# A change to a kernel

A Trainium2 kernel in raw Bass. Each change is traced through the code before it is run; then its result is given, and at the end why.

## The inputs

From the reference program:

~~~python
kernel_name = 'mk_adj_resnorm_d4_adj_r2_c87d3d'
~~~

The reference program's inputs, by name, type and shape:

~~~text
x: float32 [128, 64, 384]
adj: float32 [128, 64, 64]
L0_gnn_Wq: float32 [384, 384]
L0_gnn_Wk: float32 [384, 384]
L0_gnn_Wv: float32 [384, 384]
L0_gnn_bv: float32 [384]
L0_gnn_Wo: float32 [384, 384]
L0_gnn_bo: float32 [384]
L1_gnn_Wq: float32 [384, 384]
L1_gnn_bq: float32 [384]
L1_gnn_Wk: float32 [384, 384]
L1_gnn_bk: float32 [384]
L1_gnn_Wv: float32 [384, 384]
L1_gnn_bv: float32 [384]
L1_gnn_beta: float32 []
L2_gnn_Wl: float32 [2, 384, 384]
L2_gnn_bl: float32 [2, 384]
L2_gnn_Ws: float32 [2, 384, 384]
L2_gnn_bs: float32 [2, 384]
L2_gnn_Wr: float32 [2, 384, 384]
L2_gnn_br: float32 [2, 384]
L2_gnn_ln_w: float32 [2, 384]
L2_gnn_ln_b: float32 [2, 384]
L3_gnn_Wq: float32 [384, 384]
L3_gnn_Wk: float32 [384, 384]
L3_gnn_Wv: float32 [384, 384]
L3_gnn_bv: float32 [384]
L3_gnn_Wo: float32 [384, 384]
L3_gnn_bo: float32 [384]
~~~

## The kernel

This version passes the check below. Parts that the changes do not touch are left out, as marked.

~~~python
from contextlib import ExitStack
import concourse.bass as bass
from concourse import mybir
F32 = mybir.dt.float32
F32R = mybir.dt.float32r
ALU = mybir.AluOpType
ACT = mybir.ActivationFunctionType
AX = mybir.AxisListType
P = 128
NODES = 64
D = 384
KT = D // P
HEADS = 12
PAIRS = HEADS // 2
GPU = P // NODES
UNITS = 4
ROWS = P * UNITS
LN_EPS = 1e-5
LN_EPS_INNER = 1e-12
MASKED = -9000000000000000.0
SPLIT = ((0, 0), (1, 0), (0, 1))
def counted(value):
# ... lines 23 to 29 stand in the diff
    with eng.Fori(1, pairs - 1) as pair:
        for par in range(2):
            group(pair * 2 + par, pair, par)
    for par in range(2):
        group(groups - 2 + par, pairs - 1, par)
class Shared:
    def __init__(self, nc, ctx, first_mats):
        def sb(name, shape, dt=F32):
            return ctx.enter_context(nc.sbuf_tensor(name, shape, dt))
        self.ones = sb("ones", [P, P])
        self.ident = sb("ident", [P, P])
        self.pick = sb("pick", [P, P], F32R)
        self.mhalf = sb("mhalf", [P, 1])
        self.epst = sb("epst", [P, 1])
        self.epsi = sb("epsi", [P, 1])
        self.v2 = [sb(f"v2{b}", [P, UNITS * GPU, PAIRS, 64]) for b in range(2)]
        self.k4 = [sb(f"k4{b}", [P, GPU, KT, 4, NODES]) for b in range(2)]
        self.raw = [sb(f"raw{m}", [P, KT, D]) for m in range(4)]
        self.s_raw = [nc.alloc_semaphore(f"s_raw{m}") for m in range(4)]
        self.loads = [0] * 4
        c_const = nc.alloc_semaphore("c_const")
        c_zero = nc.alloc_semaphore("c_zero")
        c_pick = nc.alloc_semaphore("c_pick")
        with nc.Block() as block:
# ... lines 54 to 57 left out
            def _(pool):
                nc.gpsimd.memset(self.ones[:, :], 1.0).then_inc(c_const, 1)
                nc.gpsimd.memset(self.mhalf[:, :], -0.5).then_inc(c_const, 1)
                nc.gpsimd.memset(self.epst[:, :], LN_EPS).then_inc(c_const, 1)
                nc.gpsimd.memset(self.epsi[:, :], LN_EPS_INNER).then_inc(c_const, 1)
                pool.wait_ge(c_const, 4)
                nc.gpsimd.affine_select(out=self.ident[:, :], in_=self.ones[:, :], compare_op=ALU.is_equal, fill=0.0,
                                        base=0, pattern=[[-1, P]], channel_multiplier=1).then_inc(c_const, 1)
                for b in range(2):
                    nc.gpsimd.memset(self.k4[b][:, :, :, :, :], 0.0).then_inc(c_zero, 1)
            @block.vector
            def _(dve):
                nc.vector.memset(self.pick[:, :].bitcast(F32), 0.0).then_inc(c_pick, 1)
                dve.wait_ge(c_pick, 1)
                dve.wait_ge(c_const, 4)
                for row in (0, 32):
                    nc.vector.tensor_copy(self.pick[row:row + 1, :], self.ones[row:row + 1, :]).then_inc(c_const, 1)
                for b in range(2):
                    nc.vector.memset(self.v2[b][:, :, :, :], 0.0).then_inc(c_zero, 1)
    def load(self, sp, mats, free=None):
        for m, mat in enumerate(mats):
            if free:
                free(m)
            sp.dma_start(self.raw[m][:, :, :], mat.rearrange("(t p) n -> p t n", p=P)).then_inc(self.s_raw[m], 16)
            self.loads[m] += 1
class Pass:
    def __init__(self, nc, ctx, tag):
        self.nc, self.ctx, self.tag, self.sems = nc, ctx, tag, []
    def sb(self, name, shape, dt=F32):
        return self.ctx.enter_context(self.nc.sbuf_tensor(f"{self.tag}_{name}", shape, dt))
    def ps(self, name, shape):
        return self.ctx.enter_context(self.nc.psum_tensor(f"{self.tag}_{name}", shape, F32))
    def sem(self, name):
        self.sems.append(self.nc.alloc_semaphore(f"{self.tag}_{name}"))
        return self.sems[-1]
def attention_pass(nc, tag, src, dst, adj, weights, scale, transposed, wo, bv, bo, beta, edge_factor, groups,
                   shared, next_mats):
    units = groups * UNITS
    mats, row_bias_cols = weights
    NM = len(mats)
    src_g = src.rearrange("(i u p) d -> i p u d", u=UNITS, p=P)
    adj_g = adj.rearrange("(i u p) k -> i p u k", u=UNITS, p=P)
    src_u = src.rearrange("(i u p) d -> i u p d", u=UNITS, p=P)
    dst_u = dst.rearrange("(i u p) d -> i u p d", u=UNITS, p=P)
# ... lines 102 to 113 stand in the diff
        xT = [a.sb(f"xT{b}", [P, 2, KT, ROWS], F32R) for b in range(2)]
        edge = [a.sb(f"edge{b}", [P, UNITS, NODES]) for b in range(2)]
        off = a.sb("off", [P, UNITS, NODES])
        sbias = [a.sb(f"sbias{b}", [P, UNITS, NODES]) for b in range(2)]
        qT = [a.sb(f"qT{b}", [P, KT, ROWS]) for b in range(2)]
        kT = [a.sb(f"kT{b}", [P, KT, ROWS]) for b in range(2)]
        v2, k4 = shared.v2, shared.k4
# ... lines 121 to 123 left out
        pT = [a.sb(f"pT{b}", [P, PAIRS, P]) for b in range(2)]
        oT = [a.sb(f"oT{b}", [P, 2, KT, P], F32R if wo else F32) for b in range(2)]
        xr = [a.sb(f"xr{b}", [P, D]) for b in range(2)]
        res = [a.sb(f"res{b}", [P, D]) for b in range(2)]
        ln = [a.sb(f"ln{b}", [P, 10]) for b in range(2)]
        yo = [a.sb(f"yo{b}", [P, D]) for b in range(2)]
        ps_s = a.ps("ps_s", [P, 2 * 512])
        ps_t = a.ps("ps_t", [P, 2 * 512])
        ps_o = a.ps("ps_o", [P, 512])
        ps_y = a.ps("ps_y", [P, 512])
# ... lines 134 to 140 stand in the diff
        s_xr = [a.sem(f"s_xr{b}") for b in range(2)]
        s_out = [a.sem(f"s_out{b}") for b in range(2)]
        pe_x, pe_p, pe_s, pe_t, pe_o, pe_y = (a.sem(x) for x in ("pe_x", "pe_p", "pe_s", "pe_t", "pe_o", "pe_y"))
        act_x, act_qk, act_v, act_e, act_pT, act_o = (
            a.sem(x) for x in ("act_x", "act_qk", "act_v", "act_e", "act_pT", "act_o"))
        dve_x, dve_off, dve_bias, dve_k4, dve_sc, dve_mx, dve_mn, dve_sum, dve_inv, dve_o = (
            a.sem(x) for x in ("dve_x", "dve_off", "dve_bias", "dve_k4", "dve_sc", "dve_mx", "dve_mn",
# ... lines 148 to 157 stand in the diff
        def exists(i, pos):
            return inside(i + (2 if AHEAD[pos][0] == "x" else 1), groups)
        def bank_of(par, pos):
            return ps_p[(par + pos) % 2]
        def user_before(i, pos):
            while True:
                pos -= 2
                if pos < 0:
                    i, pos = i - 1, pos + len(AHEAD)
                if exists(i, pos) or isinstance(i, int) and i < -1:
                    return i, AHEAD[pos]
        block = ctx.enter_context(nc.Block())
# ... lines 170 to 179 stand in the diff
            if beta is not None:
                sp.dma_start(betas[:, :], beta.to_broadcast([P, 1])).then_inc(s_small, 16)
            sp.dma_start(edge[0][:, :, :], adj_g[0]).then_inc(s_edge[0], 16)
# ... lines 183 to 189 stand in the diff
            def group(i, pair, par):
                for s in range(UNITS):
                    n = i * UNITS + s
                    if s == 0 and inside(i + 1, groups):
                        if counted((i - 1) * UNITS + UNITS):
                            sp.wait_ge(dve_sc, (i - 1) * UNITS + UNITS)
                        sp.dma_start(edge[1 - par][:, :, :], adj_g[i + 1]).then_inc(s_edge[1 - par], 16)
                    if s == 0 and inside(i + 2, groups):
                        sp.wait_ge(pe_x, KT * (i + 2))
                        sp.dma_start(xa[:, :, :], src_g[i + 2]).then_inc(s_xa, 16)
                    if counted(n - 1):
# ... lines 201 to 212 stand in the diff
        def _(pool):
            def rstd(n, b):
                if inside(n, units):
                    pool.wait_ge(dve_mv, n + 1)
# ... lines 217 to 222 stand in the diff
                    rstd(n - 2, b)
                    pool.wait_ge(dve_mx, n + 1)
                    if counted(2 * (n - 1)):
                        pool.wait_ge(pe_t, 2 * (n - 1))
# ... lines 227 to 237 stand in the diff
        def _(pe):
            if transposed:
                for m in range(NM):
                    pe.wait_ge(s_raw[m], loaded[m])
                    for t in range(KT):
# ... lines 243 to 245 left out
                        for o in range(KT):
                            last = nc.tensor.transpose(ps_w[step % 4][:, o * P:(o + 1) * P],
                                                       raw[m][:, o, t * P:(t + 1) * P], ident[:, :])
                        last.then_inc(pe_w, 1)
            def rows_T(g, t, bank):
                for u in range(UNITS):
                    last = nc.tensor.transpose(bank[:, u * P:(u + 1) * P], xa[:, u, t * P:(t + 1) * P], ident[:, :])
                last.then_inc(pe_x, 1)
            def ahead(i, par, pos):
                if not exists(i, pos):
                    return
                bank = bank_of(par, pos)
# ... lines 258 to 261 left out
                elif kind == "v":
                    if counted(UNITS * (at + 1) + o + 1):
                        pe.wait_ge(act_v, UNITS * (at + 1) + o + 1)
# ... lines 265 to 268 left out
                if kind == "x":
                    pe.wait_ge(s_xa, 16 * (i + 3))
                    rows_T(i + 2, o, bank)
                    return
                pe.wait_ge(act_x, KT * (i + 2))
# ... lines 274 to 286 stand in the diff
                        for t in range(KT):
                            last = nc.tensor.matmul(bank[:, :], W[m][:, l, t, o * P:(o + 1) * P], rows[:, r, t, :],
                                                    start=c + t == 0, stop=c == 2 and t == KT - 1)
                last.then_inc(pe_p, 1)
            def scores(n, par, s):
                if not inside(n, units):
# ... lines 293 to 296 left out
                for t in range(KT):
                    for g in range(GPU):
                        c = s * P + g * NODES
                        last = nc.tensor.matmul(ps_s[g * NODES:(g + 1) * NODES, t * 256:(t + 1) * 256],
                                                qT[par][:, t, c:c + NODES], k4[s % 2][:, g, t, :, :],
                                                start=True, stop=True)
                last.then_inc(pe_s, 1)
            def probs_T(n, b):
                if not inside(n, units):
                    return
                pe.wait_ge(pool_p, n + 1)
                for h in range(PAIRS):
                    if h in (0, 4):
                        if counted(2 * n - 1 + (h == 4)):
                            pe.wait_ge(act_pT, 2 * n - 1 + (h == 4))
                    last = nc.tensor.transpose(ps_t[:, h * P:(h + 1) * P], pr[b][:, 2 * h:2 * h + 2, :], ident[:, :])
                    if h in (3, 5):
                        last.then_inc(pe_t, 1)
            def values(n, par, s):
# ... lines 316 to 322 stand in the diff
                    if counted(n):
                        pe.wait_ge(dve_o, n)
                for h in range(PAIRS):
                    for g in range(GPU):
                        r = 64 * (h % 2)
                        last = nc.tensor.matmul(ps_o[r:r + 64, (h // 2) * P + g * NODES:(h // 2) * P + (g + 1) * NODES],
                                                v2[par][:, GPU * s + g, h, :], pT[s % 2][:, h, g * NODES:(g + 1) * NODES],
                                                start=True, stop=True)
                last.then_inc(pe_o, 1)
            def output(n, b):
                if not inside(n, units):
                    return
                pe.wait_ge(act_o, n + 1)
                if counted(n):
                    pe.wait_ge(dve_res, n)
                if wo:
# ... lines 339 to 346 stand in the diff
                last.then_inc(pe_y, 1)
            pe.wait_ge(s_xa, 16)
            pe.wait_ge(dve_w, steps)
            for t in range(KT):
                if t == 2:
# ... lines 352 to 358 left out
            def group(i, pair, par):
# ... lines 360 to 369 left out
            over_groups(pe, groups, group)
# ... lines 371 to 374 left out
        def _(act):
            for step in range(steps):
                m, t = divmod(step, KT)
                if transposed:
                    act.wait_ge(pe_w, step + 1)
                    nc.scalar.activation(W[m][:, 0, t, :], ps_w[step % 4][:, :D], ACT.Copy).then_inc(act_w, 1)
# ... lines 381 to 392 stand in the diff
            def taken(g, gpar, idx, bank):
# ... lines 394 to 402 stand in the diff
                            act.wait_ge(dve_k4, UNITS * (g - 1))
                    out = (qT, kT)[m][gpar][:, o, :]
                    if row_bias_cols:
                        i = nc.scalar.activation(out, bank[:, :], ACT.Identity, bias=qkb[:, m, o:o + 1])
                    else:
                        i = nc.scalar.activation(out, bank[:, :], ACT.Copy)
                    i.then_inc(act_qk, 1)
                else:
# ... lines 411 to 413 left out
                    for g2 in range(GPU):
                        for odd in range(2):
                            got = bank[g2 * NODES:(g2 + 1) * NODES, :D].rearrange("p (h o d) -> p h o d", o=2, d=32)
                            i = nc.scalar.activation(v2[gpar][64 * odd:64 * odd + 64, GPU * u + g2, :, 32 * odd:32 * odd + 32],
                                                     got[:, :, odd, :], ACT.Copy)
                    i.then_inc(act_v, 1)
# ... lines 420 to 433 left out
            def probs_T(n, b):
                if not inside(n, units):
                    return
                for half, (lo, hi) in enumerate(((0, 4), (4, 6))):
                    act.wait_ge(pe_t, 2 * n + half + 1)
                    if counted(n - 1):
                        act.wait_ge(pe_o, n - 1)
                    nc.scalar.activation(pT[b][:, lo:hi, :], ps_t[:, lo * P:hi * P].rearrange("p (h q) -> p h q", q=P),
                                         ACT.Copy).then_inc(act_pT, 1)
            def exp(n, b):
                act.wait_ge(pool_sub, n + 1)
                nc.scalar.activation(pr[b][:, :, :], pr[b][:, :, :], ACT.Exp).then_inc(act_e, 1)
            def values(n, b):
                if not inside(n, units):
# ... lines 448 to 454 left out
                nc.scalar.activation(oT[b][:, 0, :, :], ps_o[:, :D].rearrange("p (t q) -> p t q", q=P),
                                     ACT.Copy).then_inc(act_o, 1)
            def group(i, pair, par):
# ... lines 458 to 465 left out
                    if not BETWEEN[s][0]:
                        exp(n, s % 2)
                    fill(i, par, s, 2)
            over_groups(act, groups, group)
            probs_T(units - 1, 1)
# ... lines 471 to 489 stand in the diff
                                        ALU.subtract).then_inc(dve_x, 1)
            def fill(i, par, s):
                for chunk in BETWEEN[s]:
                    for pos in chunk:
                        kind, t = AHEAD[pos]
                        if kind == "x" and exists(i, pos):
                            rows_T(i + 2, par, t, bank_of(par, pos))
            def edges(g, pair, gpar):
                if not inside(g, groups):
                    return
                dve.wait_ge(s_edge[gpar], 16 * (pair + 1))
                if beta is not None:
# ... lines 502 to 504 left out
                    nc.vector.scalar_tensor_tensor(out=sbias[gpar][:, :, :], in0=edge[gpar][:, :, :], scalar=betas[:, 0:1],
                                                   in1=off[:, :, :], op0=ALU.mult, op1=ALU.add).then_inc(dve_bias, 1)
                else:
                    nc.vector.tensor_scalar(sbias[gpar][:, :, :], edge[gpar][:, :, :], edge_factor, 0.0, ALU.mult, ALU.add).then_inc(dve_bias, 1)
            def spread(n, i, par, s):
                if not inside(n, units):
# ... lines 511 to 514 left out
                for j in range(4):
                    q = slice(32 * j, 32 * j + 32)
                    got = kT[par][q, :, s * P:(s + 1) * P].rearrange("p t (g k) -> p g t k", g=GPU)
                    last = nc.vector.tensor_copy(k4[s % 2][q, :, :, j, :], got)
                last.then_inc(dve_k4, 1)
            def softmax_max(n, par, s):
# ... lines 521 to 523 left out
                if counted(n - 1):
                    dve.wait_ge(pool_sub, n - 1)
                nc.vector.scalar_tensor_tensor(
                    out=sc[b][:, :, :], in0=ps_s[:, :HEADS * NODES].rearrange("p (h k) -> p h k", k=NODES), scalar=scale,
                    in1=sbias[par][:, s, :].unsqueeze(1).to_broadcast([P, HEADS, NODES]), op0=ALU.mult, op1=ALU.add,
                ).then_inc(dve_sc, 1)
                dve.wait_ge(dve_sc, n + 1)
                if counted(n - 1):
                    dve.wait_ge(pool_p, n - 1)
# ... lines 533 to 535 left out
            def softmax_sum(n, s):
                b = s % 2
                dve.wait_ge(act_e, n + 1)
                nc.vector.tensor_reduce(st[b][:, 2, :], pr[b][:, :, :], AX.X, ALU.add).then_inc(dve_sum, 1)
# ... lines 540 to 553 left out
            def low_part(n, b):
                if not inside(n, units) or not wo:
                    return
                dve.wait_ge(act_o, n + 1)
                nc.vector.tensor_tensor(oT[b][:, 1, :, :], ps_o[:, :D].rearrange("p (t q) -> p t q", q=P),
                                        oT[b][:, 0, :, :].bitcast(F32), ALU.subtract).then_inc(dve_o, 1)
            def residual(n, count, b):
# ... lines 561 to 571 stand in the diff
                if not inside(n, units):
                    return
                dve.wait_ge(pool_rs, n + 1)
                dve.wait_ge(dve_mv, n + 1)
                if counted(16 * count):
                    dve.wait_ge(s_out[b], 16 * count)
                nc.vector.tensor_scalar(yo[b][:, :], res[b][:, :], ln[b][:, 6:7], ln[b][:, 9:10], ALU.subtract,
                                        ALU.mult).then_inc(dve_y, 1)
            if row_bias_cols or beta is not None:
                dve.wait_ge(s_small, 16 * n_small)
# ... lines 582 to 590 left out
            def group(i, pair, par):
                ni[0] = i
                for s in range(UNITS):
                    n = i * UNITS + s
                    count = pair * 4 + 2 * par + s // 2 - 1
                    residual(n - 2, count, s % 2)
                    softmax_max(n, par, s)
                    normed(n - 2, count, s % 2)
# ... lines 599 to 602 left out
                    if s == 2:
                        edges(i + 1, pair + (1 if par else 0), 1 - par)
# ... lines 605 to 607 left out
            over_groups(dve, groups, group)
# ... lines 609 to 614 left out
def digcn_pass(nc, tag, src, dst, adj, mats, row_biases, ln_scale, ln_shift, residual_src, groups, shared,
               next_mats):
    units = groups * UNITS
# ... lines 618 to 621 left out
    ends = residual_src is not None
    if ends:
        res_u = residual_src.rearrange("(i u p) d -> i u p d", u=UNITS, p=P)
    with ExitStack() as ctx:
        a = Pass(nc, ctx, tag)
        W = [a.sb(f"w{m}", [P, 2, KT, D], F32R) for m in range(3)]
        ident, ones, pick, raw, s_raw = shared.ident, shared.ones, shared.pick, shared.raw, shared.s_raw
        mhalf, epst, epsi = shared.mhalf, shared.epst, shared.epsi
        loaded = [16 * n for n in shared.loads]
        brow = a.sb("brow", [P, 3, D])
        bround = a.sb("bround", [P, 3, D], F32R)
        bias = a.sb("bias", [P, 3, D], F32R)
        gain = a.sb("gain", [P, D])
        shift = a.sb("shift", [P, D])
        after = a.sb("after", [P, P])
        before = a.sb("before", [P, P])
        same = a.sb("same", [P, NODES])
# ... lines 639 to 641 left out
        half = a.sb("half", [P, UNITS, NODES])
# ... lines 643 to 660 left out
        xr = [a.sb(f"xr{b}", [P, D]) for b in range(2)]
# ... lines 662 to 669 left out
        s_edge = [a.sem(f"s_edge{b}") for b in range(2)]
        s_xr = [a.sem(f"s_xr{b}") for b in range(2)]
        s_out = [a.sem(f"s_out{b}") for b in range(2)]
        s_small, s_xa, c_zero, c_row, c_mask = (a.sem(x) for x in ("s_small", "s_xa", "c_zero", "c_row", "c_mask"))
        pe_w, act_w, dve_w = a.sem("pe_w"), a.sem("act_w"), a.sem("dve_w")
        pe_x, pe_h, pe_u, pe_a, pe_c = (a.sem(x) for x in ("pe_x", "pe_h", "pe_u", "pe_a", "pe_c"))
        act_x, act_h, act_half, act_e, act_a, act_y = (
            a.sem(x) for x in ("act_x", "act_h", "act_half", "act_e", "act_a", "act_y"))
        dve_x, dve_h, dve_u, dve_mx, dve_sum, dve_inv, dve_dsum, dve_deps, dve_rs, dve_attn, dve_wide, dve_dg, dve_part = (
            a.sem(x) for x in ("dve_x", "dve_h", "dve_u", "dve_mx", "dve_sum", "dve_inv", "dve_dsum", "dve_deps",
                               "dve_rs", "dve_attn", "dve_wide", "dve_dg", "dve_part"))
        dve_c, dve_bn, dve_mv, dve_g, dve_o, dve_r, dve_bn2, dve_mv2, dve_y = (
            a.sem(x) for x in ("dve_c", "dve_bn", "dve_mv", "dve_g", "dve_o", "dve_r", "dve_bn2", "dve_mv2", "dve_y"))
        pool_sub, pool_p, pool_d, pool_pick, pool_a, pool_ve, pool_rs, pool_ve2, pool_rs2 = (
            a.sem(x) for x in ("pool_sub", "pool_p", "pool_d", "pool_pick", "pool_a", "pool_ve", "pool_rs", "pool_ve2", "pool_rs2"))
        n_small = 3 * 2 + 2
        steps = 3 * KT
        zeros = 2
        masks = 3
        rows_ready = 3 * 2
# ... lines 690 to 692 left out
        def _(sp):
            sp.dma_start(xa[:, :, :], src_g[0]).then_inc(s_xa, 16)
            sp.dma_start(edge[0][:, :, :], adj_g[0]).then_inc(s_edge[0], 16)
            for j, b in enumerate(row_biases):
                for row in (0, 32):
                    sp.dma_start(brow[row:row + 1, j, :], b).then_inc(s_small, 16)
            sp.dma_start(gain[:, :], ln_scale.to_broadcast([P, D])).then_inc(s_small, 16)
            sp.dma_start(shift[:, :], ln_shift.to_broadcast([P, D])).then_inc(s_small, 16)
            sp.wait_ge(pe_x, KT)
            sp.dma_start(xa[:, :, :], src_g[1]).then_inc(s_xa, 16)
            shared.load(sp, next_mats, lambda m: sp.wait_ge(dve_w, KT * min(m + 1, 3)))
            def store(n, i, s):
                if inside(n, units):
                    sp.wait_ge(dve_y if ends else act_y, n + 1)
                    sp.dma_start(dst_u[i, s], yo[s % 2][:, :]).then_inc(s_out[s % 2], 16)
            def group(i, pair, par):
                for s in range(UNITS):
                    n = i * UNITS + s
                    if s == 1 and inside(i + 1, groups):
# ... lines 712 to 714 left out
                    if s == 1 and inside(i + 2, groups):
                        sp.wait_ge(pe_x, KT * (i + 2))
                        sp.dma_start(xa[:, :, :], src_g[i + 2]).then_inc(s_xa, 16)
                    if ends:
                        if counted(n - 1):
                            sp.wait_ge(dve_r, n - 1)
                        sp.dma_start(xr[s % 2][:, :], res_u[i, s]).then_inc(s_xr[s % 2], 16)
                    if s >= 2:
                        store(n - 2, i, s - 2)
                    else:
                        store(n - 2, i - 1, s + 2)
            over_groups(sp, groups, group)
            store(units - 2, groups - 1, 2)
            store(units - 1, groups - 1, 3)
# ... lines 729 to 731 left out
        def _(pool):
            nc.gpsimd.affine_select(out=after[:, :], in_=ones[:, :], compare_op=ALU.is_gt, fill=0.0,
                                    base=0, pattern=[[-1, P]], channel_multiplier=1).then_inc(c_mask, 1)
            nc.gpsimd.affine_select(out=before[:, :], in_=ones[:, :], compare_op=ALU.is_gt, fill=0.0,
                                    base=0, pattern=[[1, P]], channel_multiplier=-1).then_inc(c_mask, 1)
            nc.gpsimd.tensor_tensor(same[:, :], ident[:, 0:NODES], ident[:, NODES:P], ALU.add).then_inc(c_mask, 1)
            def attention(g, gpar, step):
                if not inside(g, groups):
                    return
                if step == 0:
                    pool.wait_ge(dve_mx, g + 1)
                    nc.gpsimd.tensor_tensor(u1[:, :, :], u0[:, :, :], st[:, 0, :].unsqueeze(2).to_broadcast([P, UNITS, NODES]),
                                            ALU.subtract).then_inc(pool_sub, 1)
                elif step == 1:
                    pool.wait_ge(dve_inv, g + 1)
                    nc.gpsimd.tensor_tensor(u3[:, :, :], u2[:, :, :], st[:, 2, :].unsqueeze(2).to_broadcast([P, UNITS, NODES]),
                                            ALU.mult).then_inc(pool_p, 1)
                    pool.wait_ge(pool_p, g + 1)
                    pool.wait_ge(s_edge[gpar], 16 * (gpair(g, gpar) + 1))
                    nc.gpsimd.tensor_tensor(u4[:, :, :], u3[:, :, :], edge[gpar][:, :, :], ALU.mult).then_inc(pool_d, 1)
                elif step == 2:
                    pool.wait_ge(dve_attn, g + 1)
                    pool.wait_ge(c_mask, masks)
                    nc.gpsimd.tensor_tensor(u6[:, :, :], u5[:, :, :], same[:, :].unsqueeze(1).to_broadcast([P, UNITS, NODES]),
                                            ALU.mult).then_inc(pool_pick, 1)
                else:
                    for m in range(2):
                        pool.wait_ge(act_a, 2 * g + m + 1)
                        nc.gpsimd.tensor_tensor(aT[gpar][:, m, 1, :, :], part[m][:, :, :],
                                                aT[gpar][:, m, 0, :, :].bitcast(F32), ALU.subtract).then_inc(pool_a, 1)
# ... lines 762 to 764 left out
            def rstd(n, b, eps, at, ready, ve, rs):
                if inside(n, units):
                    pool.wait_ge(ready, n + 1)
                    nc.gpsimd.tensor_tensor(ln[b][:, at + 2:at + 3], ln[b][:, at + 1:at + 2], eps[:, :], ALU.add).then_inc(ve, 1)
                    pool.wait_ge(ve, n + 1)
                    nc.gpsimd.tensor_tensor(ln[b][:, at + 3:at + 4], ln[b][:, at + 2:at + 3], mhalf[:, :], ALU.pow).then_inc(rs, 1)
            for step in range(4):
                attention(0, 0, step)
            def group(i, pair, par):
                pi[0] = pair
                for s in range(UNITS):
                    n = i * UNITS + s
                    if ends:
                        rstd(n - 2, s % 2, epst, 16, dve_mv2, pool_ve2, pool_rs2)
                    rstd(n - 1, (s - 1) % 2, epsi, 6, dve_mv, pool_ve, pool_rs)
                    for step in ((), (0,), (1, 2), (3,))[s]:
                        attention(i + 1, 1 - par, step)
            over_groups(pool, groups, group)
            rstd(units - 1, 1, epsi, 6, dve_mv, pool_ve, pool_rs)
            if ends:
                rstd(units - 2, 0, epst, 16, dve_mv2, pool_ve2, pool_rs2)
                rstd(units - 1, 1, epst, 16, dve_mv2, pool_ve2, pool_rs2)
        @block.tensor
        def _(pe):
            for m in range(3):
                pe.wait_ge(s_raw[m], loaded[m])
                for t in range(KT):
# ... lines 792 to 794 left out
                    for o in range(KT):
                        last = nc.tensor.transpose(ps_w[step % 4][:, o * P:(o + 1) * P],
                                                   raw[m][:, o, t * P:(t + 1) * P], ident[:, :])
                    last.then_inc(pe_w, 1)
            def rows_T(g, tiles=range(KT)):
                if not inside(g, groups):
                    return
                pe.wait_ge(s_xa, 16 * (g + 1))
                for t in tiles:
                    if counted(KT * g + t):
                        pe.wait_ge(dve_x, KT * g + t)
                    for u in range(UNITS):
                        last = nc.tensor.transpose(ps_x[:, u * P:(u + 1) * P], xa[:, u, t * P:(t + 1) * P], ident[:, :])
                    last.then_inc(pe_x, 1)
            def products(g, gpar):
                if not inside(g, groups):
# ... lines 811 to 815 left out
                for u in range(UNITS):
                    q = slice(u * P, (u + 1) * P)
                    for c in range(2):
                        for t in range(KT):
                            last = nc.tensor.matmul(ps_u[:, u * 256:(u + 1) * 256], hT[gpar][:, c, t, q],
                                                    hT[gpar][:, :, t, q], start=c + t == 0, stop=c == 1 and t == KT - 1)
                last.then_inc(pe_u, 1)
            def attention_T(g):
                if not inside(g, groups):
# ... lines 825 to 828 left out
                for u in range(UNITS):
                    last = nc.tensor.transpose(ps_a[:, u * P:(u + 1) * P], wide[:, u, :], ident[:, :])
                last.then_inc(pe_a, 1)
            def project(n, gpar, s, m):
# ... lines 833 to 838 left out
                for c, (l, r) in enumerate(SPLIT):
                    for t in range(KT):
                        nc.tensor.matmul(ps_h[m][:, :D], hT[gpar][:, l, t, s * P:(s + 1) * P], W[m][:, r, t, :],
                                         start=c + t == 0, stop=False)
                nc.tensor.matmul(ps_h[m][:, :D], pick[:, :], bias[:, m, :], start=False, stop=True).then_inc(pe_h, 1)
            def context(n, gpar, s):
                if not inside(n, units):
# ... lines 846 to 853 left out
                for m in range(2):
                    for c, (l, r) in enumerate(SPLIT):
                        last = nc.tensor.matmul(ps_c[:, :D], aT[gpar][:, m, l, s, :], hp[s % 2][:, m, r, :],
                                                start=m + c == 0, stop=m == 1 and c == 2)
                last.then_inc(pe_c, 1)
            ga = [0]
            pe.wait_ge(act_w, steps)
            pe.wait_ge(dve_w, steps)
            rows_T(0)
            products(0, 0)
            pe.wait_ge(c_zero, zeros)
            attention_T(0)
            pe.wait_ge(c_row, rows_ready)
            def group(i, pair, par):
# ... lines 868 to 885 left out
            over_groups(pe, groups, group)
# ... lines 887 to 889 left out
        def _(act):
            for step in range(steps):
                m, t = divmod(step, KT)
                act.wait_ge(pe_w, step + 1)
                nc.scalar.activation(W[m][:, 0, t, :], ps_w[step % 4][:, :D], ACT.Copy).then_inc(act_w, 1)
            act.wait_ge(s_small, 16 * n_small)
            act.wait_ge(c_zero, zeros)
            for j in range(3):
                nc.scalar.activation(bias[0:1, j, :], brow[0:1, j, :], ACT.Copy).then_inc(c_row, 1)
                nc.scalar.activation(bround[32:33, j, :], brow[32:33, j, :], ACT.Copy).then_inc(act_w, 1)
            def rows_T(g, gpar, tiles=range(KT)):
                if not inside(g, groups):
                    return
                for t in tiles:
                    act.wait_ge(pe_x, KT * g + t + 1)
                    nc.scalar.activation(hT[gpar][:, 0, t, :], ps_x[:, :], ACT.Copy).then_inc(act_x, 1)
            def attention(g, gpar, step):
                if not inside(g, groups):
                    return
                if step == 0:
# ... lines 910 to 912 left out
                    for b in range(GPU):
                        q = slice(b * NODES, (b + 1) * NODES)
                        nc.scalar.activation(half[q, :, :], ps_u[q, :].rearrange("p (u c) -> p u c", u=UNITS)[
                            :, :, P + b * NODES:P + (b + 1) * NODES], ACT.Copy).then_inc(act_half, 1)
                elif step == 1:
                    act.wait_ge(pool_sub, g + 1)
                    nc.scalar.activation(u2[:, :, :], u1[:, :, :], ACT.Exp, scale=float(D) ** -0.5).then_inc(act_e, 1)
                else:
                    for m in range(2):
                        act.wait_ge(dve_part, 2 * g + m + 1)
                        nc.scalar.activation(aT[gpar][:, m, 0, :, :], part[m][:, :, :], ACT.Copy).then_inc(act_a, 1)
            def left_right(n, b, m):
# ... lines 925 to 927 left out
                nc.scalar.activation(hp[b][:, m, 0, :], ps_h[m][:, :D], ACT.Copy).then_inc(act_h, 1)
            def relu(n, count, b):
                if inside(n, units) and not ends:
                    act.wait_ge(dve_o, n + 1)
                    if counted(16 * count):
                        act.wait_ge(s_out[b], 16 * count)
# ... lines 934 to 937 left out
            def group(i, pair, par):
                for s in range(UNITS):
# ... lines 940 to 948 left out
                    relu(n - 2, pair * 4 + 2 * par + s // 2 - 1, b)
# ... lines 950 to 953 left out
                    nc.scalar.activation(hs[b][:, :], ps_h[SELF][:, :D], ACT.Copy, scale=diag[par][:, s:s + 1]).then_inc(act_h, 1)
# ... lines 955 to 958 left out
            over_groups(act, groups, group)
# ... lines 960 to 962 left out
        def _(dve):
            nc.vector.memset(bias[:, :, :].bitcast(F32), 0.0).then_inc(c_zero, 1)
            nc.vector.memset(wide[:, :, :], 0.0).then_inc(c_zero, 1)
            for step in range(steps):
                m, t = divmod(step, KT)
                dve.wait_ge(act_w, step + 1)
                nc.vector.tensor_tensor(W[m][:, 1, t, :], ps_w[step % 4][:, :D], W[m][:, 0, t, :].bitcast(F32),
                                        ALU.subtract).then_inc(dve_w, 1)
            dve.wait_ge(act_w, steps + 3)
            dve.wait_ge(s_small, 16 * n_small)
            for j in range(3):
                nc.vector.tensor_tensor(bias[32:33, j, :], brow[32:33, j, :], bround[32:33, j, :].bitcast(F32),
                                        ALU.subtract).then_inc(c_row, 1)
            dve.wait_ge(c_mask, masks)
            def rows_T(g, gpar, tiles=range(KT)):
                if not inside(g, groups):
                    return
                for t in tiles:
                    dve.wait_ge(act_x, KT * g + t + 1)
                    nc.vector.tensor_tensor(hT[gpar][:, 1, t, :], ps_x[:, :], hT[gpar][:, 0, t, :].bitcast(F32),
                                            ALU.subtract).then_inc(dve_x, 1)
            def attention(g, gpar, step):
                if not inside(g, groups):
                    return
                if step == 0:
                    dve.wait_ge(act_half, 2 * (g + 1))
                    dve.wait_ge(pool_sub, g)
                    for b in range(GPU):
                        q = slice(b * NODES, (b + 1) * NODES)
                        nc.vector.tensor_tensor(u0[q, :, :], ps_u[q, :].rearrange("p (u c) -> p u c", u=UNITS)[
                            :, :, b * NODES:(b + 1) * NODES], half[q, :, :], ALU.add).then_inc(dve_u, 1)
                    dve.wait_ge(dve_u, 2 * (g + 1))
                    nc.vector.tensor_reduce(st[:, 0, :], u0[:, :, :], AX.X, ALU.max).then_inc(dve_mx, 1)
                elif step == 1:
                    dve.wait_ge(act_e, g + 1)
                    nc.vector.tensor_reduce(st[:, 1, :], u2[:, :, :], AX.X, ALU.add).then_inc(dve_sum, 1)
                    dve.wait_ge(dve_sum, g + 1)
                    nc.vector.reciprocal(st[:, 2, :], st[:, 1, :]).then_inc(dve_inv, 1)
                elif step == 2:
                    dve.wait_ge(pool_d, g + 1)
                    nc.vector.tensor_reduce(st[:, 3, :], u4[:, :, :], AX.X, ALU.add).then_inc(dve_dsum, 1)
                    dve.wait_ge(dve_dsum, g + 1)
                    nc.vector.tensor_scalar(st[:, 4, :], st[:, 3, :], 1e-10, 0.0, ALU.add, ALU.add).then_inc(dve_deps, 1)
# ... lines 1006 to 1010 left out
                    nc.vector.tensor_tensor(u5[:, :, :], u4[:, :, :], st[:, 5, :].unsqueeze(2).to_broadcast([P, UNITS, NODES]),
                                            ALU.mult).then_inc(dve_attn, 1)
                    dve.wait_ge(dve_attn, g + 1)
                    for b in range(GPU):
                        q = slice(b * NODES, (b + 1) * NODES)
                        nc.vector.tensor_copy(wide[q, :, b * NODES:(b + 1) * NODES], u5[q, :, :]).then_inc(dve_wide, 1)
                elif step == 3:
                    dve.wait_ge(pool_pick, g + 1)
                    nc.vector.tensor_reduce(diag[gpar][:, :], u6[:, :, :], AX.X, ALU.add).then_inc(dve_dg, 1)
                else:
# ... lines 1021 to 1023 left out
                    for m, mask in enumerate((after, before)):
                        nc.vector.tensor_tensor(part[m][:, :, :], ps_a[:, :].rearrange("p (u q) -> p u q", u=UNITS),
                                                mask[:, :].unsqueeze(1).to_broadcast([P, UNITS, P]), ALU.mult).then_inc(dve_part, 1)
            def left_right(n, b, m):
                dve.wait_ge(act_h, 3 * n + m + 1)
                nc.vector.tensor_tensor(hp[b][:, m, 1, :], ps_h[m][:, :D], hp[b][:, m, 0, :].bitcast(F32),
                                        ALU.subtract).then_inc(dve_h, 1)
            def context(n, b):
                if not inside(n, units):
# ... lines 1033 to 1035 left out
                nc.vector.tensor_tensor(c0[b][:, :], ps_c[:, :D], hs[b][:, :], ALU.add).then_inc(dve_c, 1)
                dve.wait_ge(dve_c, n + 1)
                nc.vector.bn_stats(ln[b][:, 0:6], c0[b][:, :]).then_inc(dve_bn, 1)
                dve.wait_ge(c_zero, 1)
                dve.wait_ge(dve_bn, n + 1)
                nc.vector.bn_aggr(ln[b][:, 6:8], ln[b][:, 0:6]).then_inc(dve_mv, 1)
            def inner_norm(n, count, b):
                if not inside(n, units):
                    return
                dve.wait_ge(dve_mv, n + 1)
                nc.vector.scalar_tensor_tensor(out=c1[b][:, :], in0=c0[b][:, :], scalar=ln[b][:, 6:7], in1=gain[:, :],
                                               op0=ALU.subtract, op1=ALU.mult).then_inc(dve_g, 1)
                dve.wait_ge(dve_g, n + 1)
                dve.wait_ge(pool_rs, n + 1)
# ... lines 1050 to 1052 left out
                nc.vector.scalar_tensor_tensor(out=c2[b][:, :], in0=c1[b][:, :], scalar=ln[b][:, 9:10], in1=shift[:, :],
                                               op0=ALU.mult, op1=ALU.add).then_inc(dve_o, 1)
                if ends:
                    dve.wait_ge(dve_o, n + 1)
                    dve.wait_ge(s_xr[b], 16 * (count + 1))
                    nc.vector.scalar_tensor_tensor(out=c3[b][:, :], in0=c2[b][:, :], scalar=0.0, in1=xr[b][:, :],
                                                   op0=ALU.max, op1=ALU.add).then_inc(dve_r, 1)
                    dve.wait_ge(dve_r, n + 1)
                    nc.vector.bn_stats(ln[b][:, 10:16], c3[b][:, :]).then_inc(dve_bn2, 1)
                    dve.wait_ge(c_zero, 1)
                    dve.wait_ge(dve_bn2, n + 1)
                    nc.vector.bn_aggr(ln[b][:, 16:18], ln[b][:, 10:16]).then_inc(dve_mv2, 1)
            def normed(n, count, b):
                if not inside(n, units) or not ends:
                    return
                dve.wait_ge(pool_rs2, n + 1)
                if counted(16 * count):
                    dve.wait_ge(s_out[b], 16 * count)
                nc.vector.tensor_scalar(yo[b][:, :], c3[b][:, :], ln[b][:, 16:17], ln[b][:, 19:20], ALU.subtract,
# ... lines 1072 to 1075 left out
            def group(i, pair, par):
                for s in range(UNITS):
# ... lines 1078 to 1090 left out
                    normed(n - 2, pair * 4 + 2 * par + s // 2 - 1, b)
# ... lines 1092 to 1103 left out
def graph_layers(nc, ins, out):
# ... lines 1105 to 1107 left out
    groups = x.shape[0] // ROWS
# ... lines 1109 to 1116 left out
    shared = Shared(nc, ctx, w0)
# ... lines 1118 to 1148 left out
~~~

## The check

Each version is built for the chip and then run in the instruction-level simulator with its race detector on. The run must end, and the outputs must be finite and agree with the reference within bounds. A version can fail by a data race, a semaphore race, a deadlock, NaN or inf, wrong values, a read of memory that it has not written, or a refusal by the build. The simulator fills memory that was never written with NaN and refuses most reads of bytes that still belong to an earlier tile. The race detector takes semaphore waits and drains, with what follows from them, as order. Queue order serves between TensorE's matmuls and transposes, except in the row-tile case below; on another engine it does not order a compute instruction's write after an earlier compute instruction's read, whatever the distance. It also counts as data races, when nothing orders them, two engines on one PSUM bank and 32-partition quadrant, reads included; two matmuls from different row tiles of one tiling mode into one bank and quadrant; and two Pool instructions in which different Q7 cores both read or both write the same 16 partitions, the cores being counted from each operand's start partition. A wait on an engine's compute instruction covers its earlier compute instructions. Most reads of SBUF or PSUM bytes last written under another tensor's name are refused, padding included.

## Change 1, to the kernel above

~~~diff
--- before.py
+++ after.py
@@ -23,7 +23,7 @@
     return not isinstance(value, int) or value > 0
 def inside(index, count):
     return not isinstance(index, int) or 0 <= index < count
-def over_groups(eng, groups, group, peel_first=True):
+def over_groups(eng, groups, group):
     pairs = groups // 2
     for par in range(2):
         group(par, 0, par)
@@ -102,12 +102,11 @@
     with ExitStack() as ctx:
         a = Pass(nc, ctx, tag)
         W = [a.sb(f"w{m}", [P, 2, KT, D], F32R) for m in range(NM)]
-        ident, ones, pick, raw, s_raw = shared.ident, shared.ones, shared.pick, shared.raw, shared.s_raw
-        mhalf, epst, epsi = shared.mhalf, shared.epst, shared.epsi
+        ident, raw, s_raw = shared.ident, shared.raw, shared.s_raw
+        mhalf, epst = shared.mhalf, shared.epst
         loaded = [16 * n for n in shared.loads]
-        brow = a.sb("brow", [P, 2, D])
-        bround = a.sb("bround", [P, 2, D], F32R)
-        bias = a.sb("bias", [P, 2, D], F32R)
+        bvs = a.sb("bvs", [P, PAIRS, 64])
+        bos = a.sb("bos", [P, D])
         qkb = a.sb("qkb", [P, 2, KT])
         betas = a.sb("betas", [P, 1])
         xa = a.sb("xa", [P, UNITS, D])
@@ -134,7 +133,7 @@
         ps_p = [a.ps(f"ps_p{b}", [P, 512]) for b in range(2)]
         ps_w = [*ps_p, ps_o, ps_y]
         s_small = a.sem("s_small")
-        c_zero, c_row = a.sem("c_zero"), a.sem("c_row")
+        c_zero = a.sem("c_zero")
         pe_w, act_w, dve_w = a.sem("pe_w"), a.sem("act_w"), a.sem("dve_w")
         s_xa = a.sem("s_xa")
         s_edge = [a.sem(f"s_edge{b}") for b in range(2)]
@@ -148,10 +147,10 @@
                                "dve_sum", "dve_inv", "dve_o"))
         dve_m0, dve_rinv, dve_res, dve_bn, dve_mv, dve_y = (
             a.sem(x) for x in ("dve_m0", "dve_rinv", "dve_res", "dve_bn", "dve_mv", "dve_y"))
-        pool_sub, pool_p, pool_ve, pool_rs = (a.sem(x) for x in ("pool_sub", "pool_p", "pool_ve", "pool_rs"))
-        n_small = sum(x is not None for x in (bv, bo)) * 2 + (2 if row_bias_cols else 0) + (beta is not None)
+        pool_sub, pool_p, pool_ve, pool_rs, pool_v, pool_xr = (
+            a.sem(x) for x in ("pool_sub", "pool_p", "pool_ve", "pool_rs", "pool_v", "pool_xr"))
+        n_small = 2 + (bo is not None) + (2 if row_bias_cols else 0) + (beta is not None)
         steps = NM * KT
-        rows_ready = 2 * sum(x is not None for x in (bv, bo))
         AHEAD = (("q", 0), ("x", 0), ("q", 1), ("q", 2), ("x", 1), ("k", 0), ("k", 1), ("k", 2), ("x", 2),
                  ("v", 0), ("v", 1), ("v", 2), ("v", 3))
         BETWEEN = (((), (0,), (1, 2)), ((), (3,), (4, 5)), ((6,), (7,), (8, 9)), ((10,), (11,), (12,)))
@@ -170,10 +169,13 @@
         @block.sync
         def _(sp):
             sp.dma_start(xa[:, :, :], src_g[0]).then_inc(s_xa, 16)
-            for j, b in enumerate((bv, bo)):
-                if b is not None:
-                    for row in (0, 32):
-                        sp.dma_start(brow[row:row + 1, j, :], b.rearrange("(a d) -> a d", a=1)).then_inc(s_small, 16)
+            sp.wait_ge(c_zero, 1)
+            for odd in range(2):
+                heads = bv.rearrange("(a h o d) -> a h o d", a=1, o=2, d=32)[:, :, odd, :]
+                sp.dma_start(bvs[64 * odd:64 * odd + 64, :, 32 * odd:32 * odd + 32],
+                             heads.to_broadcast([64, PAIRS, 32])).then_inc(s_small, 16)
+            if bo is not None:
+                sp.dma_start(bos[:, :], bo.rearrange("(a d) -> a d", a=1).to_broadcast([P, D])).then_inc(s_small, 16)
             for j, b in enumerate(row_bias_cols or ()):
                 sp.dma_start(qkb[:, j, :], b.rearrange("(t p) -> p t", p=P),
                              allow_slow_non_contiguous=True).then_inc(s_small, 16)
@@ -183,7 +185,7 @@
             sp.wait_ge(pe_x, KT)
             sp.dma_start(xa[:, :, :], src_g[1]).then_inc(s_xa, 16)
             shared.load(sp, next_mats, lambda m: sp.wait_ge(dve_w, KT * min(m + 1, NM)))
-            def store(n, i, s, half):
+            def store(n, i, s):
                 if inside(n, units):
                     sp.wait_ge(dve_y, n + 1)
                     sp.dma_start(dst_u[i, s], yo[s % 2][:, :]).then_inc(s_out[s % 2], 16)
@@ -201,12 +203,12 @@
                         sp.wait_ge(dve_res, n - 1)
                     sp.dma_start(xr[s % 2][:, :], src_u[i, s]).then_inc(s_xr[s % 2], 16)
                     if s >= 2:
-                        store(n - 2, i, s - 2, None)
+                        store(n - 2, i, s - 2)
                     else:
-                        store(n - 2, i - 1, s + 2, None)
+                        store(n - 2, i - 1, s + 2)
             over_groups(sp, groups, group)
-            store(units - 2, groups - 1, 2, None)
-            store(units - 1, groups - 1, 3, None)
+            store(units - 2, groups - 1, 2)
+            store(units - 1, groups - 1, 3)
             for b in range(2):
                 sp.wait_ge(s_out[b], 16 * (units // 2))
         @block.gpsimd
@@ -217,6 +219,17 @@
                     nc.gpsimd.tensor_tensor(ln[b][:, 8:9], ln[b][:, 7:8], epst[:, :], ALU.add).then_inc(pool_ve, 1)
                     pool.wait_ge(pool_ve, n + 1)
                     nc.gpsimd.tensor_tensor(ln[b][:, 9:10], ln[b][:, 8:9], mhalf[:, :], ALU.pow).then_inc(pool_rs, 1)
+            def value_bias(n, par, s):
+                pool.wait_ge(act_v, n + 1)
+                got = v2[par][:, GPU * s:GPU * s + GPU, :, :]
+                nc.gpsimd.tensor_tensor(got, got, bvs[:, :, :].unsqueeze(1).to_broadcast([P, GPU, PAIRS, 64]),
+                                        ALU.add).then_inc(pool_v, 1)
+            def output_bias(n, count, b):
+                if not inside(n, units) or bo is None:
+                    return
+                pool.wait_ge(s_xr[b], 16 * (count + 1))
+                nc.gpsimd.tensor_tensor(xr[b][:, :], xr[b][:, :], bos[:, :], ALU.add).then_inc(pool_xr, 1)
+            pool.wait_ge(s_small, 16 * n_small)
             def group(i, pair, par):
                 for s in range(UNITS):
                     n, b = i * UNITS + s, s % 2
@@ -227,11 +240,14 @@
                     nc.gpsimd.tensor_tensor(pr[b][:, :, :], sc[b][:, :, :],
                                             st[b][:, 0, :].unsqueeze(2).to_broadcast([P, HEADS, NODES]),
                                             ALU.subtract).then_inc(pool_sub, 1)
+                    value_bias(n, par, s)
+                    output_bias(n - 1, pair * 4 + 2 * par + (s - 1) // 2, (s - 1) % 2)
                     pool.wait_ge(dve_rinv, n + 1)
                     nc.gpsimd.tensor_tensor(pr[b][:, :, :], pr[b][:, :, :],
                                             st[b][:, 5, :].unsqueeze(2).to_broadcast([P, HEADS, NODES]),
                                             ALU.mult).then_inc(pool_p, 1)
             over_groups(pool, groups, group)
+            output_bias(units - 1, units // 2 - 1, 1)
             rstd(units - 2, 0)
             rstd(units - 1, 1)
         @block.tensor
@@ -274,13 +290,10 @@
                 pe.wait_ge(dve_x, KT * (i + 2))
                 rows = xT[1 - par]
                 if kind == "v":
-                    if o == 0:
-                        pe.wait_ge(c_row, rows_ready)
                     for c, (l, r) in enumerate(SPLIT):
                         for t in range(KT):
                             last = nc.tensor.matmul(bank[:, :D], rows[:, l, t, o * P:(o + 1) * P], W[2][:, r, t, :],
-                                                    start=c + t == 0, stop=False)
-                    last = nc.tensor.matmul(bank[:, :D], pick[:, :], bias[:, 0, :], start=False, stop=True)
+                                                    start=c + t == 0, stop=c == 2 and t == KT - 1)
                 else:
                     m = "qk".index(kind)
                     for c, (l, r) in enumerate(SPLIT):
@@ -316,7 +329,7 @@
                 if not inside(n, units):
                     return
                 pe.wait_ge(act_pT, 2 * (n + 1))
-                pe.wait_ge(act_v, n + 1)
+                pe.wait_ge(pool_v, n + 1)
                 if counted(n):
                     pe.wait_ge(act_o, n)
                 if wo:
@@ -339,8 +352,8 @@
                     pe.wait_ge(dve_o, n + 1)
                     for c, (l, r) in enumerate(SPLIT):
                         for t in range(KT):
-                            nc.tensor.matmul(ps_y[:, :D], oT[b][:, l, t, :], W[3][:, r, t, :], start=c + t == 0, stop=False)
-                    last = nc.tensor.matmul(ps_y[:, :D], pick[:, :], bias[:, 1, :], start=False, stop=True)
+                            last = nc.tensor.matmul(ps_y[:, :D], oT[b][:, l, t, :], W[3][:, r, t, :],
+                                                    start=c + t == 0, stop=c == 2 and t == KT - 1)
                 else:
                     for t in range(KT):
                         last = nc.tensor.transpose(ps_y[:, t * P:(t + 1) * P], oT[b][:, 0, t, :], ident[:, :])
@@ -381,12 +394,8 @@
                 else:
                     act.wait_ge(s_raw[m], loaded[m])
                     nc.scalar.activation(W[m][:, 0, t, :], raw[m][:, t, :], ACT.Copy).then_inc(act_w, 1)
-            act.wait_ge(s_small, 16 * n_small)
-            act.wait_ge(c_zero, 1)
-            for j, b in enumerate((bv, bo)):
-                if b is not None:
-                    nc.scalar.activation(bias[0:1, j, :], brow[0:1, j, :], ACT.Copy).then_inc(c_row, 1)
-                    nc.scalar.activation(bround[32:33, j, :], brow[32:33, j, :], ACT.Copy).then_inc(act_w, 1)
+            if row_bias_cols:
+                act.wait_ge(s_small, 16 * n_small)
             def rows_T(g, gpar, t, bank):
                 act.wait_ge(pe_x, KT * g + t + 1)
                 nc.scalar.activation(xT[gpar][:, 0, t, :], bank[:, :], ACT.Copy).then_inc(act_x, 1)
@@ -394,9 +403,7 @@
                 act.wait_ge(pe_p, 10 * g + idx + 1)
                 if idx < 6:
                     m, o = divmod(idx, 3)
-                    if not inside(g - 2, groups):
-                        pass
-                    else:
+                    if inside(g - 2, groups):
                         if counted(UNITS * (g - 1)):
                             act.wait_ge(pe_s, UNITS * (g - 1))
                         if counted(UNITS * (g - 1)):
@@ -471,19 +478,13 @@
             values(units - 1, 1)
         @block.vector
         def _(dve):
-            nc.vector.memset(bias[:, :, :].bitcast(F32), 0.0).then_inc(c_zero, 1)
+            nc.vector.memset(bvs[:, :, :], 0.0).then_inc(c_zero, 1)
             for step in range(steps):
                 m, t = divmod(step, KT)
                 dve.wait_ge(act_w, step + 1)
                 got = ps_w[step % 4][:, :D] if transposed else raw[m][:, t, :]
                 nc.vector.tensor_tensor(W[m][:, 1, t, :], got, W[m][:, 0, t, :].bitcast(F32),
                                         ALU.subtract).then_inc(dve_w, 1)
-            rows = [j for j, b in enumerate((bv, bo)) if b is not None]
-            if counted(steps + len(rows)):
-                dve.wait_ge(act_w, steps + len(rows))
-            for j in rows:
-                nc.vector.tensor_tensor(bias[32:33, j, :], brow[32:33, j, :], bround[32:33, j, :].bitcast(F32),
-                                        ALU.subtract).then_inc(c_row, 1)
             def rows_T(g, gpar, t, bank):
                 dve.wait_ge(act_x, KT * g + t + 1)
                 nc.vector.tensor_tensor(xT[gpar][:, 1, t, :], bank[:, :], xT[gpar][:, 0, t, :].bitcast(F32),
@@ -561,11 +562,14 @@
                 if not inside(n, units):
                     return
                 dve.wait_ge(pe_y, n + 1)
-                dve.wait_ge(s_xr[b], 16 * (count + 1))
+                if bo is None:
+                    dve.wait_ge(s_xr[b], 16 * (count + 1))
+                else:
+                    dve.wait_ge(pool_xr, n + 1)
                 nc.vector.tensor_tensor(res[b][:, :], ps_y[:, :D], xr[b][:, :], ALU.add).then_inc(dve_res, 1)
                 dve.wait_ge(dve_res, n + 1)
                 nc.vector.bn_stats(ln[b][:, 0:6], res[b][:, :]).then_inc(dve_bn, 1)
-                dve.wait_ge(c_zero, 1)
+                dve.wait_ge(s_small, 16)
                 dve.wait_ge(dve_bn, n + 1)
                 nc.vector.bn_aggr(ln[b][:, 6:8], ln[b][:, 0:6]).then_inc(dve_mv, 1)
             def normed(n, count, b):
~~~

### Trace

1. Hunks in order.
- `over_groups` loses an unused parameter.
- `brow`, `bround`, `bias` go; `bvs` [128,6,64] and `bos` [128,384], both fp32, come. SBUF shrinks: 3×3072 B out, 2×1536 B in.
- `c_row` goes; `pool_v`, `pool_xr` come; `n_small` is recounted; `rows_ready` goes.
- SP waits on `c_zero`, issues two broadcast DMAs into `bvs` and one into `bos`.
- `store` loses an unused argument.
- Pool gains `value_bias` (in-place add on `v2`), `output_bias` (in-place add on `xr`) and a wait on `s_small`.
- PE: the v projection and the output projection lose the `pick` matmul; `values` waits on `pool_v` instead of `act_v`.
- ACT loses the bias copies; it waits on `s_small` only with `row_bias_cols`. The `inside(g - 2)` branch is rewritten with the same meaning.
- DVE memsets `bvs`, loses the bias subtraction; `residual` waits on `pool_xr`; `wait_ge(c_zero, 1)` becomes `wait_ge(s_small, 16)`.

2. The layout of `v2`. ACT writes `v2[gpar][64 * odd:64 * odd + 64, GPU * u + g2, :, 32 * odd:32 * odd + 32]`. So partitions 0-63 get columns 0-31 and partitions 64-127 get columns 32-63. The other two blocks stay at the zero of the shared memset, and the `values` matmul contracts over all 128 partitions, so they must stay zero.

3. Does the in-place add accumulate? `bvs` is memset to 0, then the DMA fills partitions 64·odd.. and columns 32·odd.., the same blocks. The off blocks get 0+0 each time. The on blocks are rewritten by ACT for each group before Pool adds, so the bias lands once per use. Index match: ACT uses `(h o d)` with o=2, d=32, and `bv` is split as `(a h o d)` with 6·2·32=384. Both agree. The bias is added before the probabilities are applied, as before, so the arithmetic is the same.

4. `bvs` ordering. DVE memset increments `c_zero` to 1; `sp.wait_ge(c_zero, 1)` precedes the DMAs. The memset is DVE's first instruction, so the wait cannot cycle. The two DMAs write disjoint partitions. Pool reads after `pool.wait_ge(s_small, 16 * n_small)`, the full count, which also covers the memset through SP's wait. The last dim is 32 contiguous floats, and a repeating source is allowed. Whether `bv` can be None depends on the call sites, which are left out; the old code used `bias[:, 0, :]` unconditionally in the v projection.

5. `n_small`. The DMAs on `s_small` number 2 (`bvs`), 1 (`bos`), 2 (`qkb`) and 1 (`betas`), matching `2 + (bo is not None) + (2 if row_bias_cols else 0) + (beta is not None)`. Waits at 16·n_small are met only when all have landed.

6. The new wait `dve.wait_ge(s_small, 16)` in `residual`. Between 2 and 6 DMAs increment `s_small` by 16 each, with no wait between them. The Trainium skill, DMA: Bandwidth & Descriptors, states that each SDMA engine posts its own +1, and that with two DMAs in flight on one semaphore the later one's completions can fill the count. So the value 16 can be met by different increments. Is the wait already satisfied by an earlier ordering, so that it is harmless?
- With `row_bias_cols or beta is not None`, DVE has done `dve.wait_ge(s_small, 16 * n_small)` before the loop. The semaphore is then known to be at its final value.
- Without them, `residual(0)` first waits on `pe_y ≥ 1`. `output(0)` waits on `act_o ≥ 1`; ACT's `values` copies `ps_o` after PE `values(0)` (its wait lines 448-454 are left out, though the copy reads what PE wrote). PE `values(0)` waits on `pool_v ≥ 1`, and Pool raised that after its full wait on `s_small`. So all increments precede the wait at 16.
The wait is reached only after the final count, and the suspicion closes on `pe.wait_ge(pool_v, n + 1)`.

7. `value_bias` against ACT. `act_v` counts one per unit; n=0 waits for 1, n=5 for 6. Unit n's v block is written during the previous group, so the wait is the one PE used before. ACT's rewrite of `v2[gpar]` two groups later must follow Pool's write and PE's read; the waits of that branch (411-413) are left out. Any wait there on `pe_o` for unit n covers PE `values(n)`, which follows `pool_v ≥ n+1`. The slots `GPU*s:GPU*s+GPU` of different units are disjoint in bytes.

8. Pool to Pool. Every new Pool operand starts at partition 0 and spans 128 partitions, as do its neighbours, so each Q7 core touches its own 16 partitions. Two Pool adds on the same `v2` slot are 8 units apart, joined through `pool_v`, PE, ACT and `act_v`. All operands are in SBUF. The `bvs` operand has three free dims, one with step 0, which fits the 4-D layout.

9. `output_bias` counts. For unit k, `s_xr[k % 2]` reaches 16·(k//2+1). The call passes count = pair·4 + 2·par + (s−1)//2 for unit n−1.
- n=0: unit −1 is skipped by `inside`.
- n=1: count 0, b=0, wait 16, unit 0. Right.
- n=2: count 0, b=1, unit 1. Right.
- n=4 (par 1, s 0): count 2−1=1, b=1, wait 32; unit 3 needs 32.
- n=8 (pair 1, par 0, s 0): count 3, wait 64; unit 7 needs 64.
- Tail: count units//2−1, wait 16·units/2, the last load on b=1.
`pool_xr` reaches k+1 after unit k, the value `residual` waits for.

10. Can `s_xr[b]` overshoot, or `xr[b]` be reloaded early? SP loads unit k+2 only after `dve_res ≥ k+1`. `residual(k)` waits on `pool_xr ≥ k+1`. So Pool's wait and write, then DVE's read, precede the reload.

11. Deadlock. Pool in trip n needs the load of unit n−1, which needs `dve_res ≥ n−2`, that is `residual(n−3)` in DVE trip n−1. That needs `pool_xr ≥ n−2`, raised in Pool trip n−2, and `pe_y`. DVE `residual(n−2)` in trip n needs `pool_xr ≥ n−1` from Pool trip n−1, after `dve_mx ≥ n` from DVE trip n−1. SP's load of n−1 sits behind stores up to unit n−4, needing `normed(n−4)` from DVE trip n−2. Every dependency points backwards. `value_bias(n)` needs the v fill of the previous group; v3 stands in that group's s=3 chunk, for use at s=3 of the next. Pool's opening wait needs only DMAs issued before `sp.wait_ge(pe_x, KT)`.

12. Removed waits. ACT's `s_small` wait guarded `brow` and `qkb`; `qkb` is still guarded. `c_zero` and `c_row` guarded `bias`, now gone. The DVE `act_w` wait served the bias subtraction, now gone. The matmul groups keep `start` on their first matmul and now stop at c=2, t=2; `then_inc` goes on the last one. With `wo` false and `bo` set, `bo` would now be added where it was not before; the call sites are left out.

13. Weighing. No printed line gives a certain fault. The riskiest new items are the partial wait `dve.wait_ge(s_small, 16)`, closed by the chain through `pe.wait_ge(pool_v, n + 1)`, and the in-place Pool write of `v2`, closed by `act_v` and `pool_v`. Some risk remains from the strided broadcast DMA at build time and from a semaphore race on the partial wait. The version is forecast to pass.

Verdict before the run: it passes the check (chance of passing: 77 in 100).

### Result

The version passed the check.

## Why change 1 passed

A near version failed with a data race:

~~~text
RaceCondition: Serialization hazard (Pool instruction with Q7 core 4 reading SBUF partitions 64-79 then Pool instruction with Q7 core 0 reading SBUF partitions 64-79): the earlier instruction is Pool instruction #14 and engine Pool is only synchronized with Pool instructions through #12 when the current instruction issues; two Q7 cores both reading, or both writing, the same 16 SBUF partitions at the same time can corrupt data and hang the Pool engine (seen on trn2 hardware). Make the Pool engine wait for the earlier instruction's completion before it issues the current one.
Earlier instruction:
[cut]
~~~

From that version to this one (the hunks that bear on the fault; one other is left out):

~~~diff
--- before.py
+++ after.py
@@ -106,5 +106,5 @@
         mhalf, epst = shared.mhalf, shared.epst
         loaded = [16 * n for n in shared.loads]
-        bvs = a.sb("bvs", [P, D])
+        bvs = a.sb("bvs", [P, PAIRS, 64])
         bos = a.sb("bos", [P, D])
         qkb = a.sb("qkb", [P, 2, KT])
@@ -134,4 +134,5 @@
         ps_w = [*ps_p, ps_o, ps_y]
         s_small = a.sem("s_small")
+        c_zero = a.sem("c_zero")
         pe_w, act_w, dve_w = a.sem("pe_w"), a.sem("act_w"), a.sem("dve_w")
         s_xa = a.sem("s_xa")
@@ -169,7 +170,11 @@
         def _(sp):
             sp.dma_start(xa[:, :, :], src_g[0]).then_inc(s_xa, 16)
-            for on_all, b in ((bvs, bv), (bos, bo)):
-                if b is not None:
-                    sp.dma_start(on_all[:, :], b.rearrange("(a d) -> a d", a=1).to_broadcast([P, D])).then_inc(s_small, 16)
+            sp.wait_ge(c_zero, 1)
+            for odd in range(2):
+                heads = bv.rearrange("(a h o d) -> a h o d", a=1, o=2, d=32)[:, :, odd, :]
+                sp.dma_start(bvs[64 * odd:64 * odd + 64, :, 32 * odd:32 * odd + 32],
+                             heads.to_broadcast([64, PAIRS, 32])).then_inc(s_small, 16)
+            if bo is not None:
+                sp.dma_start(bos[:, :], bo.rearrange("(a d) -> a d", a=1).to_broadcast([P, D])).then_inc(s_small, 16)
             for j, b in enumerate(row_bias_cols or ()):
                 sp.dma_start(qkb[:, j, :], b.rearrange("(t p) -> p t", p=P),
@@ -217,10 +222,7 @@
             def value_bias(n, par, s):
                 pool.wait_ge(act_v, n + 1)
-                for odd in range(2):
-                    keys = slice(64 * odd, 64 * odd + 64)
-                    got = v2[par][keys, GPU * s:GPU * s + GPU, :, 32 * odd:32 * odd + 32]
-                    b = bvs[keys, :].rearrange("p (h o d) -> p h o d", o=2, d=32)[:, :, odd, :]
-                    last = nc.gpsimd.tensor_tensor(got, got, b.unsqueeze(1).to_broadcast([64, GPU, PAIRS, 32]), ALU.add)
-                last.then_inc(pool_v, 1)
+                got = v2[par][:, GPU * s:GPU * s + GPU, :, :]
+                nc.gpsimd.tensor_tensor(got, got, bvs[:, :, :].unsqueeze(1).to_broadcast([P, GPU, PAIRS, 64]),
+                                        ALU.add).then_inc(pool_v, 1)
             def output_bias(n, count, b):
                 if not inside(n, units) or bo is None:
@@ -477,4 +479,5 @@
         @block.vector
         def _(dve):
+            nc.vector.memset(bvs[:, :, :], 0.0).then_inc(c_zero, 1)
             for step in range(steps):
                 m, t = divmod(step, KT)
~~~

The value bias could most easily have broken on Pool. `v2` holds even heads on partitions 0-63 and odd heads on partitions 64-127, which invites one add per half. The near version did that: with `keys = slice(64 * odd, 64 * odd + 64)`, the second add starts at partition 64. The check counts Q7 cores from each operand's start partition, so core 0 reads partitions 64-79. Every full-width Pool `tensor_tensor` reads those partitions with core 4. The message names exactly that pair of cores; the earlier instruction is cut, likely the `pr`/`sc` subtract just before `value_bias`, which no Pool wait covers. The Trainium skill, GPSIMD Engine Reference, says consecutive Pool instructions are no barrier between cores.

Here `got = v2[par][:, GPU * s:GPU * s + GPU, :, :]` spans all 128 partitions from partition 0, so each core keeps its 16. That needs `bvs` shaped `[P, PAIRS, 64]` with zero off blocks: `nc.vector.memset(bvs[:, :, :], 0.0)`, ordered before the two DMAs by `sp.wait_ge(c_zero, 1)`. Behaviour on the chip: not run.

The trace in hindsight. Step 8 decided it: every new Pool operand starts at partition 0 and spans 128 partitions. Steps 3 and 4 supplied the zero padding and its order. The result settles the two doubts of step 13: the build accepts the strided broadcast DMA, and `dve.wait_ge(s_small, 16)` raises no semaphore race. Steps 6 and 7 rested on left-out ACT waits, step 11 partly on left-out loop bodies, and steps 4 and 12 on the left-out call sites; the run confirms their outcome, not the chains they assumed.

To carry over. When a change adds a Pool instruction, check the start partition of each operand against its Pool neighbours: an operand starting at partition 64 beside full-width ones puts a different Q7 core on the same 16 partitions, which, where both read or both write them, is a race unless Pool first waits for the earlier instruction's completion or drains; a wait on something else, such as `pool.wait_ge(act_v, n + 1)`, need not cover it.
